# A change to a kernel

A Trainium2 kernel in raw Bass. Each change is traced through the code before it is run; then its result is given, and at the end why.

## The inputs

From the reference program:

~~~python
kernel_name = 'mk_xattn_ffn_d2_seqx_r8_6b52ad'
~~~

The reference program's inputs, by name, type and shape:

~~~text
x: float32 [8, 128, 512]
ctx_4096: float32 [8, 128, 512]
L0_xattn_Wt: float32 [128, 128]
L0_xattn_Wp: float32 [128, 128]
L0_xattn_Wg: float32 [128, 128]
L0_xattn_Wz: float32 [128, 16]
L0_xattn_gn_w: float32 [128]
L0_xattn_gn_b: float32 [128]
L0_ffn_weight_q: float32 [512, 512]
L0_ffn_fp8_scales: float32 [2048]
L0_ffn_bias: float32 [512]
L1_xattn_Wq: float32 [1536, 512]
L1_xattn_Wk: float32 [384, 512]
L1_xattn_Wv: float32 [384, 512]
L1_xattn_Wo: float32 [512, 1536]
L1_ffn_kernel: float32 [512, 512]
L1_ffn_bias: float32 [512]
~~~

## The kernel

This version passes the check below. Parts that the changes do not touch are left out, as marked.

~~~python
from contextlib import ExitStack
import concourse.bass as bass
from concourse import mybir
F32 = mybir.dt.float32
F32R = mybir.dt.float32r
BF16 = mybir.dt.bfloat16
ALU = mybir.AluOpType
ACT = mybir.ActivationFunctionType
AX = mybir.AxisListType
P = 128
B = 8
D = 512
KC = D // P
GROUPS = 8
GROUP = P // GROUPS
H, KV, HD = 16, 4, 96
G = H // KV
HQ, HKV = H * HD, KV * HD
S = 2 * P
EPS = 1e-5
SCALE = HD ** -0.5
BOUND8, BOUND16 = 127.0, 32767.0
MAGIC = 1.5 * 2.0 ** 23
PASS = 4
PASSES = B // PASS
Q_COL = 0
KV_COL = Q_COL + KC * HQ
O_COL = KV_COL + KC * 2 * HKV
W_COLS = O_COL + HQ // P * D
UNIT = 1024
UNITS = W_COLS // UNIT
KERNEL_AFTER = 9
GN_BANK = 7
KMAX_BANK, KSCALE_BANK = 2, 3
HI, LO = 0, 1
def upto(b, per, k):
    return b * per + k
def wait_apart(eng, sem, count, passed):
    eng.wait_ge(sem, count)
    eng.sem_inc(passed, 1)
class Steps:
    def __init__(self, eng, sem, b, per):
        self.eng, self.sem, self.b, self.per, self.k = eng, sem, b, per, 0
    def done(self, ins):
        self.k += 1
        ins.then_inc(self.sem, 1)
    def settle(self):
        self.eng.wait_ge(self.sem, self.k if self.per is None else upto(self.b, self.per, self.k))
    def settle_apart(self, passed):
        wait_apart(self.eng, self.sem, upto(self.b, self.per, self.k), passed)
    def end(self):
        assert self.k == self.per, (self.k, self.per)
def products(nc, out, pairs):
    last = None
    n = len(pairs)
    for i, ((lh, ll), (rh, rl)) in enumerate(pairs):
        nc.tensor.matmul(out, lh, rh, start=(i == 0), stop=False)
        nc.tensor.matmul(out, lh, rl, start=False, stop=False)
        last = nc.tensor.matmul(out, ll, rh, start=False, stop=(i == n - 1))
    return last
def build(nc, x, ctx, ctx_t, consts, l0_w, wz_t, gn, ffn_w, ffn_scales, ffn_bias, weights,
          kernel_w, kernel_bias, out):
    with ExitStack() as stack:
        def sb(name, shape, dt, where=stack):
            return where.enter_context(nc.sbuf_tensor(name, shape, dt))
        def sem(name, where=stack):
            return where.enter_context(nc.semaphore(name))
        x2_dram = nc.dram_tensor("x2_scratch", [B * P, D], F32, kind="Internal").ap()
# ... lines 69 to 77 left out
        psum = stack.enter_context(nc.psum_tensor("psum", [P, 8, D], F32))
# ... lines 79 to 82 left out
def phase1(nc, sb_in, sem_in, psum, x, ctx, consts, l0_w, wz_t, gn, ffn_w, ffn_scales, ffn_bias,
           weights, kernel_w, kernel_bias, x2_dram, w_raw, w_split, ident, ident16, kernel_q, kernel_scale,
           bias_q):
    with ExitStack() as stack:
        def sb(name, shape, dt=F32):
            return sb_in(name, shape, dt, stack)
        def sem(name):
            return sem_in(name, stack)
# ... lines 91 to 136 left out
        def group(i):
            return range(i * PASS, (i + 1) * PASS)
        def unit_on_dve(u):
            return int(u % 3 == 2)
        def unit_low(eng, e, u):
            eng.wait_ge(unit_hi, u + 1)
            low, raw, high = (w[:, u * UNIT:(u + 1) * UNIT] for w in (w_split[LO], w_raw, w_split[HI]))
            e.tensor_tensor(low, raw, high.bitcast(F32), ALU.subtract)\
                .then_inc(unit_lo[unit_on_dve(u)], 1)
        with nc.Block() as block:
            @block.sync
            def _(sp):
                def rows_in(dst, src, i, arrived):
                    for b in group(i):
                        sp.dma_start(dst[:, b, :], src[b * P:(b + 1) * P, :]).then_inc(arrived[b], 16)
# ... lines 152 to 191 left out
                def ln_root(i, sem_in_, sem_out):
                    pool.wait_ge(sem_in_, i + 1)
                    inverse_root(rstd, mv[:, i * PASS:(i + 1) * PASS, 1], i, sem_out)
                def gn_root(i):
                    pool.wait_ge(gvar_ready, i + 1)
                    inverse_root(gn_t, gvar[:, i * PASS:(i + 1) * PASS], i, gn_rstd)
                def sums(i):
                    for b in group(i):
                        pool.wait_ge(ln0_done, b + 1)
                        pool.wait_ge(c_in[b], 16)
                        nc.gpsimd.tensor_tensor(xs[:, b, :], xs[:, b, :], cs[:, b, :], ALU.add)\
                            .then_inc(sum_done, 1)
                def biases(i):
                    for b in group(i):
                        pool.wait_ge(ln1_done, b + 1)
                        nc.gpsimd.tensor_tensor(xs[:, b, :], xs[:, b, :], ffn_bias_sb[:], ALU.add)\
                            .then_inc(bias_done, 1)
                def units(first, last):
                    for u in range(first, last):
                        if not unit_on_dve(u):
                            unit_low(pool, nc.gpsimd, u)
# ... lines 213 to 228 left out
            @block.scalar
            def _(act):
                def units(first, last):
                    for u in range(first, last):
                        act.wait_ge(unit_in[u], 16)
                        cols = slice(u * UNIT, (u + 1) * UNIT)
                        nc.scalar.copy(w_split[HI][:, cols], w_raw[:, cols]).then_inc(unit_hi, 1)
                def p_copy(i):
                    for b in group(i):
                        act.wait_ge(p_mm, b + 1)
                        nc.scalar.copy(t[:, b, :], psum[:, b % PASS, :]).then_inc(p_out, 1)
                def z_copy(i):
                    for b in group(i):
                        act.wait_ge(z_mm, b + 1)
                        act.wait_ge(weighed, b + 1)
                        nc.scalar.copy(t[:, b, :], psum[:, b % PASS, :]).then_inc(z_out, 1)
                def y_normal(i):
                    act.wait_ge(gn_done, 2 * i + 2)
                    for b in group(i):
                        nc.scalar.activation(t[:, b, :], t[:, b, :], ACT.Identity, bias=gn_t[:, b:b + 1],
                                             scale=gn_s[:, b:b + 1]).then_inc(y_out, 1)
                def ln_t_copy(first, last):
                    for b in range(first, last):
                        act.wait_ge(ln_t_mm, b + 1)
                        if b >= 2:
                            act.wait_ge(ffn_mm, b - 1)
                        nc.scalar.copy(ln_t[:, b % 2], psum[:, b % 2, :].rearrange("p (k t) -> p k t", k=KC))\
                            .then_inc(ln_t_out, 1)
                act.wait_ge(wzt_mm, 1)
                nc.scalar.copy(wzt_sb[:], psum[:, 7, 0:P]).then_inc(wzt_out, 1)
                p_copy(0)
                z_copy(0)
                p_copy(1)
                y_normal(0)
                z_copy(1)
                act.wait_ge(const_in, 32)
                nc.scalar.copy(ident16[:], ident[:]).then_inc(ident16_made, 1)
                units(0, 2)
                y_normal(1)
# ... lines 268 to 281 left out
            def _(v):
                s = Steps(v, step, 0, None)
                def columns(i):
                    return slice(i * PASS, (i + 1) * PASS)
# ... lines 286 to 299 left out
                def normalise(i, sem_in_, sem_out):
                    v.wait_ge(sem_in_, i + 1)
                    for b in group(i):
                        nc.vector.tensor_scalar(t[:, b, :], xs[:, b, :], mv[:, b, 0:1], rstd[:, b:b + 1],
                                                ALU.subtract, ALU.mult).then_inc(sem_out, 1)
# ... lines 305 to 313 left out
                def z_moments(i):
                    moments(i, t, lambda b: v.wait_ge(z_out, b + 1))
                    aggregate(i, None)
                    nc.vector.tensor_copy(gn_in[:, i, 1, :], mv[:, columns(i), 0]).then_inc(gn_ready, 1)
# ... lines 318 to 330 left out
                def group_variance(i):
                    at = columns(i)
                    v.wait_ge(dev_mm, i + 1)
                    nc.vector.scalar_tensor_tensor(gvar[:, at], psum[:, GN_BANK, 2 * PASS:3 * PASS], 1.0 / GROUP,
                                                   gn_s[:, at], ALU.mult, ALU.mult).then_inc(gvar_ready, 1)
# ... lines 336 to 361 left out
                def units(first, last):
                    for u in range(first, last):
                        if unit_on_dve(u):
                            unit_low(v, nc.vector, u)
# ... lines 366 to 374 left out
                def kernel_maxima():
                    v.wait_ge(kernel_in, 16)
                    nc.vector.tensor_reduce(k_max, k_raw.rearrange("p k n -> p n k"), AX.X, ALU.max,
                                            apply_absolute_value=True).then_inc(kmax_ready, 1)
# ... lines 379 to 409 left out
                for i in range(PASSES):
                    moments(i, xs, lambda b: v.wait_ge(x_in[b], 16))
                    aggregate(i, ln0_mv)
                    normalise(i, ln0_rstd, ln0_done)
# ... lines 414 to 443 left out
                def context_weights():
                    pe.wait_ge(l0_in, 16)
                    pe.wait_ge(wz_in, 16 * GROUPS)
                    nc.tensor.matmul(psum[:, 7, 0:P], l0_sb[:, 2, :], wz_blocks[:], start=True, stop=True)\
                        .then_inc(wzt_mm, 1)
# ... lines 449 to 464 left out
                def z(i):
                    for b in group(i):
                        pe.wait_ge(p_out, b + 1)
                        nc.tensor.matmul(psum[:, b % PASS, :], wzt_sb[:], cs[:, b, :], start=True, stop=True)\
                            .then_inc(z_mm, 1)
# ... lines 470 to 477 left out
                def deviation_sums(i):
                    pe.wait_ge(dev_ready, i + 1)
                    nc.tensor.matmul(psum[:, GN_BANK, 2 * PASS:3 * PASS], group_ones[:],
                                     dev[:, i * PASS:(i + 1) * PASS], start=True, stop=True).then_inc(dev_mm, 1)
                def transpose(b):
                    pe.wait_ge(ln1_done, b + 1)
                    if b >= 2:
                        pe.wait_ge(ln_t_out, b - 1)
                    for k in range(KC):
                        ins = nc.tensor.transpose(psum[:, b % 2, k * P:(k + 1) * P],
                                                  t[:, b, k * P:(k + 1) * P], ident[:])
                    ins.then_inc(ln_t_mm, 1)
# ... lines 490 to 503 left out
                def kernel_spread():
                    pe.wait_ge(diag_ready, 1)
                    for n in range(2):
                        nc.tensor.matmul(psum[:, (KSCALE_BANK, KMAX_BANK)[n], :], k_ones, k_diag[:, n, :],
                                         start=True, stop=True).then_inc(spread, 1)
# ... lines 509 to 540 left out
def phase2(nc, sb_in, sem_in, psum, ctx_t, x2_dram, out, w_split, ident, ident16, kernel_q,
           kernel_scale, bias_q):
    with ExitStack() as stack:
        def sb(name, shape, dt=F32):
            return sb_in(name, shape, dt, stack)
        def sem(name):
            return sem_in(name, stack)
        def weight(col, k, cols, start, width):
            at = col + k * cols + start
            return [w_split[p][:, at:at + width] for p in (HI, LO)]
        hid = sb("hid", [P, 2, KC, S], F32R)
        ctx_raw = sb("ctx_raw", [P, KC, P])
# ... lines 553 to 556 left out
        xq_t = sb("xq_t", [P, KC, P], BF16)
        q_t = sb("q_t", [HD, 2, H, P], F32R)
        k_t = sb("k_t", [HD, 2, KV, S], F32R)
        val = sb("val", [P, 2, 2, HKV], F32R)
        probs = sb("probs", [P, 2, G * S])
        q_sb = probs[:].rearrange("p a n -> p (a n)")[:, 0:HQ]
        p_t = sb("p_t", [P, 2, 2, G * P], F32R)
        o_t = sb("o_t", [P, 2, KV * 3, P], F32R)
        o_move = sb("o_move", [HD, 2, P], F32R)
        neg_max = sb("neg_max", [P, 2, G])
        rsum = sb("rsum", [P, 2, G])
        rinv = sb("rinv", [P, 2, G])
        stats = sb("stats2", [P, 2, 6])
        mv = sb("mv2", [P, 2, 2])
        rstd = sb("rstd2", [P, 2])
        small = sb("small2", [P, 8])
        minus_half, var_eps = sb("minus_half2", [P, 1]), sb("var_eps2", [P, 2])
        pool_passed, dve_passed, sp_passed = sem("pool_passed2"), sem("dve_passed2"), sem("sp_passed")
        pool_ready, lat_eps, c_eps = sem("pool_ready"), sem("lat_eps"), sem("c_eps")
        ctx_in, x2n_in, x2c_in, moved, stored = (
            sem("ctx_in"), sem("x2n_in"), sem("x2c_in"), sem("moved"), sem("stored"))
        lat_step, lat_rstd, c_rstd, c_step = sem("lat_step"), sem("lat_rstd"), sem("c_rstd"), sem("c_step")
        ctx_hi, ctx_lo, lat_mm, lat_hi, lat_lo = (
            sem("ctx_hi"), sem("ctx_lo"), sem("lat_mm"), sem("lat_hi"), sem("lat_lo"))
        v_mm, v_hi, v_lo = sem("v_mm"), sem("v_hi"), sem("v_lo")
        q_mm, q_out, qt_mm, qt_hi, qt_lo = sem("q_mm"), sem("q_out"), sem("qt_mm"), sem("qt_hi"), sem("qt_lo")
        kt_mm, kt_hi, kt_lo = sem("kt_mm"), sem("kt_hi"), sem("kt_lo")
        s_mm, max_done, exp_done, inv_done, scaled = (
            sem("s_mm"), sem("max_done"), sem("exp_done"), sem("inv_done"), sem("scaled"))
        pt_mm, pt_hi, pt_lo = sem("pt_mm"), sem("pt_hi"), sem("pt_lo")
        pv_mm, o_hi, o_lo = sem("pv_mm"), sem("o_hi"), sem("o_lo")
        wo_mm, x3_done, xq_done, xqt_mm, xqt_out, y_mm, y_biased, out_step, out_done = (
            sem("wo_mm"), sem("x3_done"), sem("xq_done"), sem("xqt_mm"), sem("xqt_out"), sem("y_mm"),
            sem("y_biased"), sem("out_step"), sem("out_done"))
        S_BANK = [2, 0]
        PT_BANK = [4, 5]
        PV_BANK, WO_BANK = 6, 7
        LAT_BANK = 7
        Q_BANK = [4, 5, 6]
        QT_BANK = [0, 1, 4, 5]
        KT_BANK = [7, 4]
        V_BANK = 6
        def scores(g):
            return psum[:, S_BANK[g % 2]:S_BANK[g % 2] + 2, :].rearrange("p a (h s) -> p (a h) s", s=S)
        DOUBLE = 16 * 3 * KV
        C_STEPS, SCALED_STEP = 14, 10
        with nc.Block() as block:
            @block.sync
            def _(sp):
                def load_next(n, row):
                    sp.dma_start(x2_next[:], x2_dram[bass.ds(row, P), :]).then_inc(x2n_in, 16)
                    sp.dma_start(ctx_raw[:], ctx_t[bass.ds(n, 1), :, :].rearrange("b (k p) t -> p (b k) t", p=P))\
                        .then_inc(ctx_in, 16)
                def move(b, g):
                    sp.wait_ge(o_lo, upto(b, KV, g + 1))
                    for c in range(3):
                        sp.dma_start(o_t[HD:P, :, 3 * g + c, :].bitcast(F32),
                                     o_move[32 * c:32 * c + 32, :, :].bitcast(F32)).then_inc(moved, 16)
                def store(b, row):
                    sp.wait_ge(out_done, b + 1)
                    sp.dma_start(out[bass.ds(row, P), :], x2_cur[:]).then_inc(stored, 16)
                    wait_apart(sp, stored, upto(b, 16, 16), sp_passed)
                def batch(b, last, f):
                    def row(n):
                        return n * P if isinstance(n, int) else sp.snap(n * P)
                    this = row(b)
                    before = None if last is None else row(last)
                    following = None if f is None else row(f)
                    move(b, 0)
                    move(b, 1)
                    if f is not None:
                        sp.wait_ge(lat_mm, b + 2)
                        sp.wait_ge(ctx_lo, b + 2)
                        load_next(f, following)
                    if last is not None:
                        store(last, before)
                    sp.dma_start(x2_cur[:], x2_dram[bass.ds(this, P), :]).then_inc(x2c_in, 16)
                    move(b, 2)
                    move(b, 3)
# ... lines 636 to 655 left out
                def latent_root(n):
                    wait_apart(pool, lat_step, upto(n, 3, 2), pool_passed)
                    inverse_root(n, 0, lat_eps, lat_rstd)
                def ctx_low(n):
                    pool.wait_ge(ctx_hi, n + 1)
                    nc.gpsimd.tensor_tensor(hid[:, LO, :, 0:P], ctx_raw[:], hid[:, HI, :, 0:P].bitcast(F32),
                                            ALU.subtract).then_inc(ctx_lo, 1)
                def dense_root(b):
                    wait_apart(pool, c_step, upto(b, C_STEPS, 2), pool_passed)
                    inverse_root(b, 1, c_eps, c_rstd)
                def dense_biased(b):
                    pool.wait_ge(c_step, upto(b, C_STEPS, SCALED_STEP))
                    nc.gpsimd.tensor_tensor(work[:], work[:], bias_q[:], ALU.add).then_inc(y_biased, 1)
# ... lines 669 to 680 left out
                def project(b, f):
                    if f is not None:
                        latent_root(f)
                    if b is not None:
                        dense_root(b)
                        dense_biased(b)
                    if f is not None:
                        ctx_low(f)
                    if b is not None:
                        quantise_out(b)
# ... lines 691 to 698 left out
            def _(act):
                def ctx_high(n):
                    if not isinstance(n, int) or n >= 1:
                        act.wait_ge(v_mm, upto(n, 2, 0))
                    act.wait_ge(ctx_in, upto(n, 16, 16))
                    nc.scalar.copy(hid[:, HI, :, 0:P], ctx_raw[:]).then_inc(ctx_hi, 1)
                def lat_high(n):
                    act.wait_ge(lat_mm, n + 1)
                    nc.scalar.copy(hid[:, HI, :, P:S], psum[:, LAT_BANK, :].rearrange("p (k t) -> p k t", k=KC))\
                        .then_inc(lat_hi, 1)
                def v_high(n, c):
                    act.wait_ge(v_mm, upto(n, 2, c + 1))
                    nc.scalar.copy(val[:, HI, c, :], psum[:, V_BANK, 0:HKV]).then_inc(v_hi, 1)
                def exps(b, g):
                    act.wait_ge(max_done, upto(b, KV, g + 1))
                    if g >= 2:
                        act.wait_ge(pt_mm, upto(b, 2 * KV, 2 * g - 2))
                    for h in range(G):
                        ins = nc.scalar.activation(
                            probs[:, g % 2, h * S:(h + 1) * S], scores(g)[:, h, :], ACT.Exp,
                            bias=neg_max[:, g % 2, h:h + 1], accum_out=rsum[:, g % 2, h:h + 1])
                    ins.then_inc(exp_done, 1)
                def pt_high(b, g):
                    for c in range(2):
                        act.wait_ge(pt_mm, upto(b, 2 * KV, 2 * g + c + 1))
                        if g >= 1:
                            act.wait_ge(pv_mm, upto(b, KV, g))
                        nc.scalar.copy(p_t[:, HI, c, :], psum[:, PT_BANK[c], :]).then_inc(pt_hi, 1)
                def o_high(b, g):
                    act.wait_ge(pv_mm, upto(b, KV, g + 1))
                    if g >= 1:
                        act.wait_ge(moved, upto(b, DOUBLE, 48 * g))
                    nc.scalar.copy(o_t[0:HD, HI, 3 * g:3 * g + 3, :],
                                   psum[0:HD, PV_BANK, 0:3 * P].rearrange("p (h t) -> p h t", h=3))
                    nc.scalar.copy(o_move[:, HI, :], psum[0:HD, PV_BANK, 3 * P:4 * P]).then_inc(o_hi, 1)
                def heads(b, n):
                    pt_high(b, 0)
                    exps(b, 2)
                    exps(b, 3)
                    o_high(b, 0)
                    pt_high(b, 1)
                    if n is not None:
                        kt_high(n, 0)
                    o_high(b, 1)
                    pt_high(b, 2)
                    o_high(b, 2)
                    pt_high(b, 3)
                    o_high(b, 3)
                def q_copy(n, j):
                    act.wait_ge(q_mm, upto(n, 3, j + 1))
                    nc.scalar.mul(q_sb[:, j * D:(j + 1) * D], psum[:, Q_BANK[j], :], SCALE).then_inc(q_out, 1)
                def kt_high(n, j):
                    act.wait_ge(kt_mm, upto(n, 2, j + 1))
                    nc.scalar.copy(k_t[:, HI, 2 * j:2 * j + 2, :],
                                   psum[0:HD, KT_BANK[j], :].rearrange("p (h s) -> p h s", h=2)).then_inc(kt_hi, 1)
                def qt_high(n, g):
                    act.wait_ge(qt_mm, upto(n, KV, g + 1))
                    nc.scalar.copy(q_t[:, HI, G * g:G * g + G, :],
                                   psum[0:HD, QT_BANK[g], :].rearrange("p (h t) -> p h t", h=G)).then_inc(qt_hi, 1)
                def quantised(b):
                    act.wait_ge(xqt_mm, b + 1)
                    nc.scalar.copy(xq_t[:], psum[:, WO_BANK, :].bitcast(BF16)[:, 0:D].rearrange(
                        "p (k t) -> p k t", k=KC)).then_inc(xqt_out, 1)
                def project(n, b, f):
                    q_copy(n, 0)
                    q_copy(n, 1)
                    qt_high(n, 0)
                    q_copy(n, 2)
                    qt_high(n, 1)
                    qt_high(n, 2)
                    qt_high(n, 3)
                    v_high(n, 0)
                    if b is not None:
                        quantised(b)
                    exps(n, 0)
                    exps(n, 1)
                    kt_high(n, 1)
                    v_high(n, 1)
                    if f is not None:
                        ctx_high(f)
                        lat_high(f)
                ctx_high(0)
                lat_high(0)
                kt_high(0, 0)
                project(0, None, 1)
                with act.Fori(0, B - 2) as b:
                    heads(b, b + 1)
                    project(b + 1, b, b + 2)
                heads(B - 2, B - 1)
                project(B - 1, B - 2, None)
                heads(B - 1, None)
                quantised(B - 1)
            @block.vector
            def _(v):
                def lat_moments(n):
                    v.wait_ge(x2n_in, upto(n, 16, 16))
                    nc.vector.bn_stats(stats[:, 0, :], x2_next[:]).then_inc(lat_step, 1)
                    wait_apart(v, lat_step, upto(n, 3, 1), dve_passed)
                    nc.vector.bn_aggr(mv[:, 0, :], stats[:, 0, :]).then_inc(lat_step, 1)
                def lat_normal(n):
                    v.wait_ge(lat_rstd, n + 1)
                    nc.vector.tensor_scalar(x2_next[:], x2_next[:], mv[:, 0, 0:1], rstd[:, 0:1], ALU.subtract,
                                            ALU.mult).then_inc(lat_step, 1)
                def low(dst, src, high, sem_out):
                    nc.vector.tensor_tensor(dst, src, high.bitcast(F32), ALU.subtract).then_inc(sem_out, 1)
                def lat_low(n):
                    v.wait_ge(lat_hi, n + 1)
                    low(hid[:, LO, :, P:S], psum[:, LAT_BANK, :].rearrange("p (k t) -> p k t", k=KC),
                        hid[:, HI, :, P:S], lat_lo)
                def v_low(n, c):
                    v.wait_ge(v_hi, upto(n, 2, c + 1))
                    low(val[:, LO, c, :], psum[:, V_BANK, 0:HKV], val[:, HI, c, :], v_lo)
                def maxima(b, g):
                    v.wait_ge(s_mm, upto(b, KV, g + 1))
                    nc.vector.tensor_reduce(neg_max[:, g % 2, :], scores(g), AX.X, ALU.max, negate=True)\
                        .then_inc(max_done, 1)
                def scale_probs(b, g):
                    v.wait_ge(exp_done, upto(b, KV, g + 1))
                    nc.vector.reciprocal(rinv[:, g % 2, :], rsum[:, g % 2, :]).then_inc(inv_done, 1)
                    v.wait_ge(inv_done, upto(b, KV, g + 1))
                    for h in range(G):
                        at = probs[:, g % 2, h * S:(h + 1) * S]
                        ins = nc.vector.tensor_scalar(at, at, rinv[:, g % 2, h:h + 1], None, ALU.mult)
                    ins.then_inc(scaled, 1)
                def pt_low(b, g):
                    for c in range(2):
                        v.wait_ge(pt_hi, upto(b, 2 * KV, 2 * g + c + 1))
                        low(p_t[:, LO, c, :], psum[:, PT_BANK[c], :], p_t[:, HI, c, :], pt_lo)
                def o_low(b, g):
                    v.wait_ge(o_hi, upto(b, KV, g + 1))
                    nc.vector.tensor_tensor(
                        o_t[0:HD, LO, 3 * g:3 * g + 3, :],
                        psum[0:HD, PV_BANK, 0:3 * P].rearrange("p (h t) -> p h t", h=3),
                        o_t[0:HD, HI, 3 * g:3 * g + 3, :].bitcast(F32), ALU.subtract)
                    low(o_move[:, LO, :], psum[0:HD, PV_BANK, 3 * P:4 * P], o_move[:, HI, :], o_lo)
                def heads(b, n):
                    maxima(b, 2)
                    pt_low(b, 0)
                    maxima(b, 3)
                    scale_probs(b, 2)
                    o_low(b, 0)
                    pt_low(b, 1)
                    scale_probs(b, 3)
                    if n is not None:
                        kt_low(n, 0)
                    o_low(b, 1)
                    pt_low(b, 2)
                    o_low(b, 2)
                    pt_low(b, 3)
                    o_low(b, 3)
                def kt_low(n, j):
                    v.wait_ge(kt_hi, upto(n, 2, j + 1))
                    low(k_t[:, LO, 2 * j:2 * j + 2, :], psum[0:HD, KT_BANK[j], :].rearrange("p (h s) -> p h s", h=2),
                        k_t[:, HI, 2 * j:2 * j + 2, :], kt_lo)
                def qt_low(n, g):
                    v.wait_ge(qt_hi, upto(n, KV, g + 1))
                    low(q_t[:, LO, G * g:G * g + G, :], psum[0:HD, QT_BANK[g], :].rearrange("p (h t) -> p h t", h=G),
                        q_t[:, HI, G * g:G * g + G, :], qt_lo)
                def quantise_in(b, s, meanwhile):
                    v.wait_ge(wo_mm, b + 1)
                    v.wait_ge(x2c_in, upto(b, 16, 16))
                    nc.vector.tensor_tensor(x2_cur[:], psum[:, WO_BANK, :], x2_cur[:], ALU.add).then_inc(x3_done, 1)
                    v.wait_ge(x3_done, b + 1)
                    s.done(nc.vector.bn_stats(stats[:, 1, :], x2_cur[:]))
                    s.settle_apart(dve_passed)
                    s.done(nc.vector.bn_aggr(mv[:, 1, :], stats[:, 1, :]))
                    meanwhile()
                    v.wait_ge(c_rstd, b + 1)
                    s.done(nc.vector.tensor_scalar(work[:], x2_cur[:], mv[:, 1, 0:1], rstd[:, 1:2], ALU.subtract,
                                                   ALU.mult))
                    s.settle()
                    quant_scale(nc, s, work[:], small, 0, BOUND8)
                    s.done(nc.vector.tensor_scalar(work[:], work[:], small[:, 2:3], BOUND8, ALU.mult, ALU.min))
                    s.settle()
                    s.done(nc.vector.tensor_scalar(work[:], work[:], -BOUND8, MAGIC, ALU.max, ALU.add))
                    s.settle()
                    nc.vector.tensor_scalar(xq[:], work[:], MAGIC, None, ALU.subtract).then_inc(xq_done, 1)
                def dense_scaled(b, s):
                    v.wait_ge(y_mm, b + 1)
                    s.done(nc.vector.scalar_tensor_tensor(work[:], psum[:, WO_BANK, :], small[:, 1:2],
                                                          kernel_scale[:], ALU.mult, ALU.mult))
                def scale_out(b, s):
                    v.wait_ge(y_biased, b + 1)
                    quant_scale(nc, s, work[:], small, 4, BOUND8)
                    s.end()
                def project(n, b, f):
                    s = Steps(v, c_step, b, C_STEPS)
                    if f is not None:
                        lat_moments(f)
                        lat_normal(f)
                    if b is not None:
                        quantise_in(b, s, lambda: qt_low(n, 0))
                    else:
                        qt_low(n, 0)
                    for g in range(1, KV):
                        qt_low(n, g)
                    v_low(n, 0)
                    maxima(n, 0)
                    maxima(n, 1)
                    if b is not None:
                        dense_scaled(b, s)
                    scale_probs(n, 0)
                    if b is not None:
                        scale_out(b, s)
                    kt_low(n, 1)
                    scale_probs(n, 1)
                    v_low(n, 1)
                    if f is not None:
                        lat_low(f)
                lat_moments(0)
# ... lines 909 to 913 left out
                    heads(b, b + 1)
                    project(b + 1, b, b + 2)
                heads(B - 2, B - 1)
                project(B - 1, B - 2, None)
                heads(B - 1, None)
                s = Steps(v, c_step, B - 1, C_STEPS)
                quantise_in(B - 1, s, lambda: None)
                dense_scaled(B - 1, s)
                scale_out(B - 1, s)
            @block.tensor
            def _(pe):
                def lat_transpose(n, b):
                    pe.wait_ge(lat_step, upto(n, 3, 3))
                    if b is not None:
                        pe.wait_ge(c_step, upto(b, C_STEPS, SCALED_STEP))
                    for k in range(KC):
                        ins = nc.tensor.transpose(psum[:, LAT_BANK, k * P:(k + 1) * P],
                                                  x2_next[:, k * P:(k + 1) * P], ident[:])
                    ins.then_inc(lat_mm, 1)
                def hidden(k, at, width):
                    return [hid[:, p, k, at:at + width] for p in (HI, LO)]
                def values(n, c):
                    if c == 0:
                        pe.wait_ge(q_out, upto(n, 3, 3))
                    else:
                        pe.wait_ge(v_lo, upto(n, 2, 1))
                    products(nc, psum[:, V_BANK, 0:HKV], [
                        (hidden(k, c * P, P), weight(KV_COL, k, 2 * HKV, HKV, HKV)) for k in range(KC)])\
                        .then_inc(v_mm, 1)
                def queries(n, j):
                    products(nc, psum[:, Q_BANK[j], :], [
                        (hidden(k, P, P), weight(Q_COL, k, HQ, j * D, D)) for k in range(KC)]).then_inc(q_mm, 1)
                def keys(n, j):
                    if j == 0:
                        pe.wait_ge(lat_lo, n + 1)
                        pe.wait_ge(ctx_lo, n + 1)
                    else:
                        pe.wait_ge(qt_lo, upto(n, KV, 3))
                    for h in range(2):
                        ins = products(nc, psum[0:HD, KT_BANK[j], h * S:(h + 1) * S], [
                            (weight(KV_COL, k, 2 * HKV, (2 * j + h) * HD, HD), hidden(k, 0, S))
                            for k in range(KC)])
                    ins.then_inc(kt_mm, 1)
                def query_transpose(n, g):
                    pe.wait_ge(q_out, upto(n, 3, [1, 2, 3, 3][g]))
                    for h in range(G):
                        at = (G * g + h) * HD
                        ins = nc.tensor.transpose(psum[0:HD, QT_BANK[g], h * P:(h + 1) * P], q_sb[:, at:at + HD],
                                                  ident[:])
                    ins.then_inc(qt_mm, 1)
                def head_scores(b, g):
                    pe.wait_ge(qt_lo, upto(b, KV, g + 1))
                    if g % 2 == 0:
                        pe.wait_ge(kt_lo, upto(b, 2, g // 2 + 1))
                    if g >= 2:
                        pe.wait_ge(exp_done, upto(b, KV, g - 1))
                    for h in range(G):
                        ins = products(nc, scores(g)[:, h, :], [
                            ([q_t[:, p, G * g + h, :] for p in (HI, LO)], [k_t[:, p, g, :] for p in (HI, LO)])])
                    ins.then_inc(s_mm, 1)
                def prob_transpose(b, g):
                    pe.wait_ge(scaled, upto(b, KV, g + 1))
                    for c in range(2):
                        if g >= 1:
                            pe.wait_ge(pt_lo, upto(b, 2 * KV, 2 * (g - 1) + c + 1))
                        else:
                            pe.wait_ge([kt_lo, qt_lo][c], upto(b, [2, KV][c], [2, KV][c]))
                        for h in range(G):
                            at = h * S + c * P
                            ins = nc.tensor.transpose(psum[:, PT_BANK[c], h * P:(h + 1) * P],
                                                      probs[:, g % 2, at:at + P], ident[:])
                        ins.then_inc(pt_mm, 1)
                def attend(b, g):
                    pe.wait_ge(pt_lo, upto(b, 2 * KV, 2 * g + 2))
                    if g >= 1:
                        pe.wait_ge(o_lo, upto(b, KV, g))
                    else:
                        pe.wait_ge(v_lo, upto(b, 2, 2))
                    products(nc, psum[0:HD, PV_BANK, :], [
                        ([val[:, p, c, g * HD:(g + 1) * HD] for p in (HI, LO)], [p_t[:, p, c, :] for p in (HI, LO)])
                        for c in range(2)]).then_inc(pv_mm, 1)
                def merge(b, g):
                    pe.wait_ge(moved, upto(b, DOUBLE, 48 * (g + 1)))
                    for c in range(3):
                        oh, ol = [o_t[:, p, 3 * g + c, :] for p in (HI, LO)]
                        wh, wl = weight(O_COL, 3 * g + c, D, 0, D)
                        first, last = g == 0 and c == 0, g == KV - 1 and c == 2
                        nc.tensor.matmul(psum[:, WO_BANK, :], oh, wh, start=first, stop=False)
                        nc.tensor.matmul(psum[:, WO_BANK, :], oh, wl, start=False, stop=False)
                        ins = nc.tensor.matmul(psum[:, WO_BANK, :], ol, wh, start=False, stop=last)
                    if last:
                        ins.then_inc(wo_mm, 1)
                def heads(b, n):
                    head_scores(b, 2)
                    prob_transpose(b, 0)
                    head_scores(b, 3)
                    prob_transpose(b, 1)
                    attend(b, 0)
                    if n is not None:
                        keys(n, 0)
                    prob_transpose(b, 2)
                    attend(b, 1)
                    if n is not None:
                        pe.wait_ge(kt_lo, upto(n, 2, 1))
                    else:
                        pe.wait_ge(c_step, upto(b - 1, C_STEPS, SCALED_STEP))
                    merge(b, 0)
                    prob_transpose(b, 3)
                    attend(b, 2)
                    merge(b, 1)
                    attend(b, 3)
                def dense_transpose(b):
                    pe.wait_ge(xq_done, b + 1)
                    for k in range(KC):
                        ins = nc.tensor.transpose(psum[:, WO_BANK, :].bitcast(BF16)[:, k * P:(k + 1) * P],
                                                  xq[:, k * P:(k + 1) * P], ident16[:])
                    ins.then_inc(xqt_mm, 1)
                def dense(b):
                    pe.wait_ge(xqt_out, b + 1)
                    for k in range(KC):
                        ins = nc.tensor.matmul(psum[:, WO_BANK, :], xq_t[:, k, :], kernel_q[:, k, :], start=(k == 0),
                                               stop=(k == KC - 1))
                    ins.then_inc(y_mm, 1)
                def project(n, b, f):
                    if b is not None:
                        pe.wait_ge(pt_lo, upto(b, 2 * KV, 2 * KV))
                    queries(n, 0)
                    if b is not None:
                        merge(b, 2)
                        merge(b, 3)
                    queries(n, 1)
                    query_transpose(n, 0)
                    if b is not None:
                        pe.wait_ge(o_lo, upto(b, KV, KV))
                    queries(n, 2)
                    for g in range(1, KV):
                        query_transpose(n, g)
                    values(n, 0)
                    head_scores(n, 0)
                    if b is not None:
                        dense_transpose(b)
                    head_scores(n, 1)
                    if b is not None:
                        dense(b)
                    keys(n, 1)
                    values(n, 1)
                    if f is not None:
                        lat_transpose(f, b)
                lat_transpose(0, None)
                keys(0, 0)
                project(0, None, 1)
                with pe.Fori(0, B - 2) as b:
                    heads(b, b + 1)
                    project(b + 1, b, b + 2)
                heads(B - 2, B - 1)
                project(B - 1, B - 2, None)
                heads(B - 1, None)
                merge(B - 1, 2)
                merge(B - 1, 3)
                dense_transpose(B - 1)
                dense(B - 1)
def kernel(x, ctx_4096, L0_xattn_Wt, L0_xattn_Wp, L0_xattn_Wg, L0_xattn_Wz, L0_xattn_gn_w, L0_xattn_gn_b,
# ... lines 1076 to 1080 left out
    def chunks(w):
        return np.asarray(w).reshape(-1, P, w.shape[1])
# ... lines 1083 to 1105 left out
    args = [nc.dram_tensor(f"in_{n}", a.shape, mybir.dt.from_np(a.dtype), kind="ExternalInput").ap()
            for n, a in arrays.items()]
    out = nc.dram_tensor("out_x", (B * P, D), F32, kind="ExternalOutput").ap()
# ... lines 1109 to 1112 left out
~~~

## The check

Each version is built for the chip and then run in the instruction-level simulator with its race detector on. The run must end, and the outputs must be finite and agree with the reference within bounds. A version can fail by a data race, a semaphore race, a deadlock, NaN or inf, wrong values, a read of memory that it has not written, or a refusal by the build. The simulator fills memory that was never written with NaN and refuses most reads of bytes that still belong to an earlier tile. The race detector takes semaphore waits and drains, with what follows from them, as order. Queue order serves between TensorE's matmuls and transposes, except in the row-tile case below; on another engine it does not order a compute instruction's write after an earlier compute instruction's read, whatever the distance. It also counts as data races, when nothing orders them, two engines on one PSUM bank and 32-partition quadrant, reads included; two matmuls from different row tiles of one tiling mode into one bank and quadrant; and two Pool instructions in which different Q7 cores both read or both write the same 16 partitions, the cores being counted from each operand's start partition. A wait on an engine's compute instruction covers its earlier compute instructions. Most reads of SBUF or PSUM bytes last written under another tensor's name are refused, padding included.

## Change 1, to the kernel above

~~~diff
--- before.py
+++ after.py
@@ -562,7 +562,7 @@
         q_sb = probs[:].rearrange("p a n -> p (a n)")[:, 0:HQ]
         p_t = sb("p_t", [P, 2, 2, G * P], F32R)
         o_t = sb("o_t", [P, 2, KV * 3, P], F32R)
-        o_move = sb("o_move", [HD, 2, P], F32R)
+        o_move = sb("o_move", [HD, 2, 2, P], F32R)
         neg_max = sb("neg_max", [P, 2, G])
         rsum = sb("rsum", [P, 2, G])
         rinv = sb("rinv", [P, 2, G])
@@ -573,8 +573,8 @@
         minus_half, var_eps = sb("minus_half2", [P, 1]), sb("var_eps2", [P, 2])
         pool_passed, dve_passed, sp_passed = sem("pool_passed2"), sem("dve_passed2"), sem("sp_passed")
         pool_ready, lat_eps, c_eps = sem("pool_ready"), sem("lat_eps"), sem("c_eps")
-        ctx_in, x2n_in, x2c_in, moved, stored = (
-            sem("ctx_in"), sem("x2n_in"), sem("x2c_in"), sem("moved"), sem("stored"))
+        ctx_in, x2n_in, x2c_in, stored = sem("ctx_in"), sem("x2n_in"), sem("x2c_in"), sem("stored")
+        moved = [[sem(f"moved_{parity}{c}") for c in range(3)] for parity in range(2)]
         lat_step, lat_rstd, c_rstd, c_step = sem("lat_step"), sem("lat_rstd"), sem("c_rstd"), sem("c_step")
         ctx_hi, ctx_lo, lat_mm, lat_hi, lat_lo = (
             sem("ctx_hi"), sem("ctx_lo"), sem("lat_mm"), sem("lat_hi"), sem("lat_lo"))
@@ -592,13 +592,12 @@
         PT_BANK = [4, 5]
         PV_BANK, WO_BANK = 6, 7
         LAT_BANK = 7
-        Q_BANK = [4, 5, 6]
-        QT_BANK = [0, 1, 4, 5]
-        KT_BANK = [7, 4]
-        V_BANK = 6
+        Q_BANK = [2, 3, 0]
+        QT_BANK = [4, 5, 1, 6]
+        KT_BANK = [7, 5]
+        V_BANK = [4, 6]
         def scores(g):
             return psum[:, S_BANK[g % 2]:S_BANK[g % 2] + 2, :].rearrange("p a (h s) -> p (a h) s", s=S)
-        DOUBLE = 16 * 3 * KV
         C_STEPS, SCALED_STEP = 14, 10
         with nc.Block() as block:
             @block.sync
@@ -611,7 +610,7 @@
                     sp.wait_ge(o_lo, upto(b, KV, g + 1))
                     for c in range(3):
                         sp.dma_start(o_t[HD:P, :, 3 * g + c, :].bitcast(F32),
-                                     o_move[32 * c:32 * c + 32, :, :].bitcast(F32)).then_inc(moved, 16)
+                                     o_move[32 * c:32 * c + 32, g % 2, :, :].bitcast(F32)).then_inc(moved[g % 2][c], 16)
                 def store(b, row):
                     sp.wait_ge(out_done, b + 1)
                     sp.dma_start(out[bass.ds(row, P), :], x2_cur[:]).then_inc(stored, 16)
@@ -708,7 +707,7 @@
                         .then_inc(lat_hi, 1)
                 def v_high(n, c):
                     act.wait_ge(v_mm, upto(n, 2, c + 1))
-                    nc.scalar.copy(val[:, HI, c, :], psum[:, V_BANK, 0:HKV]).then_inc(v_hi, 1)
+                    nc.scalar.copy(val[:, HI, c, :], psum[:, V_BANK[c], 0:HKV]).then_inc(v_hi, 1)
                 def exps(b, g):
                     act.wait_ge(max_done, upto(b, KV, g + 1))
                     if g >= 2:
@@ -726,11 +725,12 @@
                         nc.scalar.copy(p_t[:, HI, c, :], psum[:, PT_BANK[c], :]).then_inc(pt_hi, 1)
                 def o_high(b, g):
                     act.wait_ge(pv_mm, upto(b, KV, g + 1))
-                    if g >= 1:
-                        act.wait_ge(moved, upto(b, DOUBLE, 48 * g))
+                    if g >= 2:
+                        for c in range(3):
+                            act.wait_ge(moved[g % 2][c], upto(b, 32, 16))
                     nc.scalar.copy(o_t[0:HD, HI, 3 * g:3 * g + 3, :],
                                    psum[0:HD, PV_BANK, 0:3 * P].rearrange("p (h t) -> p h t", h=3))
-                    nc.scalar.copy(o_move[:, HI, :], psum[0:HD, PV_BANK, 3 * P:4 * P]).then_inc(o_hi, 1)
+                    nc.scalar.copy(o_move[:, g % 2, HI, :], psum[0:HD, PV_BANK, 3 * P:4 * P]).then_inc(o_hi, 1)
                 def heads(b, n):
                     pt_high(b, 0)
                     exps(b, 2)
@@ -739,10 +739,14 @@
                     pt_high(b, 1)
                     if n is not None:
                         kt_high(n, 0)
+                    pt_high(b, 2)
                     o_high(b, 1)
-                    pt_high(b, 2)
+                    if n is not None:
+                        q_copy(n, 0)
+                    pt_high(b, 3)
                     o_high(b, 2)
-                    pt_high(b, 3)
+                    if n is not None:
+                        q_copy(n, 1)
                     o_high(b, 3)
                 def q_copy(n, j):
                     act.wait_ge(q_mm, upto(n, 3, j + 1))
@@ -760,11 +764,9 @@
                     nc.scalar.copy(xq_t[:], psum[:, WO_BANK, :].bitcast(BF16)[:, 0:D].rearrange(
                         "p (k t) -> p k t", k=KC)).then_inc(xqt_out, 1)
                 def project(n, b, f):
-                    q_copy(n, 0)
-                    q_copy(n, 1)
                     qt_high(n, 0)
+                    qt_high(n, 1)
                     q_copy(n, 2)
-                    qt_high(n, 1)
                     qt_high(n, 2)
                     qt_high(n, 3)
                     v_high(n, 0)
@@ -780,6 +782,8 @@
                 ctx_high(0)
                 lat_high(0)
                 kt_high(0, 0)
+                q_copy(0, 0)
+                q_copy(0, 1)
                 project(0, None, 1)
                 with act.Fori(0, B - 2) as b:
                     heads(b, b + 1)
@@ -807,7 +811,7 @@
                         hid[:, HI, :, P:S], lat_lo)
                 def v_low(n, c):
                     v.wait_ge(v_hi, upto(n, 2, c + 1))
-                    low(val[:, LO, c, :], psum[:, V_BANK, 0:HKV], val[:, HI, c, :], v_lo)
+                    low(val[:, LO, c, :], psum[:, V_BANK[c], 0:HKV], val[:, HI, c, :], v_lo)
                 def maxima(b, g):
                     v.wait_ge(s_mm, upto(b, KV, g + 1))
                     nc.vector.tensor_reduce(neg_max[:, g % 2, :], scores(g), AX.X, ALU.max, negate=True)\
@@ -830,7 +834,7 @@
                         o_t[0:HD, LO, 3 * g:3 * g + 3, :],
                         psum[0:HD, PV_BANK, 0:3 * P].rearrange("p (h t) -> p h t", h=3),
                         o_t[0:HD, HI, 3 * g:3 * g + 3, :].bitcast(F32), ALU.subtract)
-                    low(o_move[:, LO, :], psum[0:HD, PV_BANK, 3 * P:4 * P], o_move[:, HI, :], o_lo)
+                    low(o_move[:, g % 2, LO, :], psum[0:HD, PV_BANK, 3 * P:4 * P], o_move[:, g % 2, HI, :], o_lo)
                 def heads(b, n):
                     maxima(b, 2)
                     pt_low(b, 0)
@@ -841,10 +845,10 @@
                     scale_probs(b, 3)
                     if n is not None:
                         kt_low(n, 0)
+                    pt_low(b, 2)
                     o_low(b, 1)
-                    pt_low(b, 2)
+                    pt_low(b, 3)
                     o_low(b, 2)
-                    pt_low(b, 3)
                     o_low(b, 3)
                 def kt_low(n, j):
                     v.wait_ge(kt_hi, upto(n, 2, j + 1))
@@ -854,7 +858,7 @@
                     v.wait_ge(qt_hi, upto(n, KV, g + 1))
                     low(q_t[:, LO, G * g:G * g + G, :], psum[0:HD, QT_BANK[g], :].rearrange("p (h t) -> p h t", h=G),
                         q_t[:, HI, G * g:G * g + G, :], qt_lo)
-                def quantise_in(b, s, meanwhile):
+                def quantise_in(b, s):
                     v.wait_ge(wo_mm, b + 1)
                     v.wait_ge(x2c_in, upto(b, 16, 16))
                     nc.vector.tensor_tensor(x2_cur[:], psum[:, WO_BANK, :], x2_cur[:], ALU.add).then_inc(x3_done, 1)
@@ -862,7 +866,6 @@
                     s.done(nc.vector.bn_stats(stats[:, 1, :], x2_cur[:]))
                     s.settle_apart(dve_passed)
                     s.done(nc.vector.bn_aggr(mv[:, 1, :], stats[:, 1, :]))
-                    meanwhile()
                     v.wait_ge(c_rstd, b + 1)
                     s.done(nc.vector.tensor_scalar(work[:], x2_cur[:], mv[:, 1, 0:1], rstd[:, 1:2], ALU.subtract,
                                                    ALU.mult))
@@ -886,12 +889,12 @@
                     if f is not None:
                         lat_moments(f)
                         lat_normal(f)
+                    qt_low(n, 0)
+                    qt_low(n, 1)
                     if b is not None:
-                        quantise_in(b, s, lambda: qt_low(n, 0))
-                    else:
-                        qt_low(n, 0)
-                    for g in range(1, KV):
-                        qt_low(n, g)
+                        quantise_in(b, s)
+                    qt_low(n, 2)
+                    qt_low(n, 3)
                     v_low(n, 0)
                     maxima(n, 0)
                     maxima(n, 1)
@@ -917,7 +920,7 @@
                 project(B - 1, B - 2, None)
                 heads(B - 1, None)
                 s = Steps(v, c_step, B - 1, C_STEPS)
-                quantise_in(B - 1, s, lambda: None)
+                quantise_in(B - 1, s)
                 dense_scaled(B - 1, s)
                 scale_out(B - 1, s)
             @block.tensor
@@ -933,14 +936,13 @@
                 def hidden(k, at, width):
                     return [hid[:, p, k, at:at + width] for p in (HI, LO)]
                 def values(n, c):
-                    if c == 0:
-                        pe.wait_ge(q_out, upto(n, 3, 3))
-                    else:
-                        pe.wait_ge(v_lo, upto(n, 2, 1))
-                    products(nc, psum[:, V_BANK, 0:HKV], [
+                    pe.wait_ge(qt_lo, upto(n, KV, [1, 4][c]))
+                    products(nc, psum[:, V_BANK[c], 0:HKV], [
                         (hidden(k, c * P, P), weight(KV_COL, k, 2 * HKV, HKV, HKV)) for k in range(KC)])\
                         .then_inc(v_mm, 1)
-                def queries(n, j):
+                def queries(n, j, b):
+                    if b is not None:
+                        pe.wait_ge(exp_done, upto(b, KV, [3, 3, 4][j]))
                     products(nc, psum[:, Q_BANK[j], :], [
                         (hidden(k, P, P), weight(Q_COL, k, HQ, j * D, D)) for k in range(KC)]).then_inc(q_mm, 1)
                 def keys(n, j):
@@ -948,21 +950,25 @@
                         pe.wait_ge(lat_lo, n + 1)
                         pe.wait_ge(ctx_lo, n + 1)
                     else:
-                        pe.wait_ge(qt_lo, upto(n, KV, 3))
+                        pe.wait_ge(qt_lo, upto(n, KV, 2))
                     for h in range(2):
                         ins = products(nc, psum[0:HD, KT_BANK[j], h * S:(h + 1) * S], [
                             (weight(KV_COL, k, 2 * HKV, (2 * j + h) * HD, HD), hidden(k, 0, S))
                             for k in range(KC)])
                     ins.then_inc(kt_mm, 1)
-                def query_transpose(n, g):
+                def query_transpose(n, g, b):
                     pe.wait_ge(q_out, upto(n, 3, [1, 2, 3, 3][g]))
+                    if b is not None and g <= 1:
+                        pe.wait_ge(pt_lo, upto(b, 2 * KV, 2 * KV))
+                    elif b is not None and g == 3:
+                        pe.wait_ge(o_lo, upto(b, KV, KV))
                     for h in range(G):
                         at = (G * g + h) * HD
                         ins = nc.tensor.transpose(psum[0:HD, QT_BANK[g], h * P:(h + 1) * P], q_sb[:, at:at + HD],
                                                   ident[:])
                     ins.then_inc(qt_mm, 1)
                 def head_scores(b, g):
-                    pe.wait_ge(qt_lo, upto(b, KV, g + 1))
+                    pe.wait_ge(qt_lo, upto(b, KV, [1, 3, 3, 4][g]))
                     if g % 2 == 0:
                         pe.wait_ge(kt_lo, upto(b, 2, g // 2 + 1))
                     if g >= 2:
@@ -977,7 +983,7 @@
                         if g >= 1:
                             pe.wait_ge(pt_lo, upto(b, 2 * KV, 2 * (g - 1) + c + 1))
                         else:
-                            pe.wait_ge([kt_lo, qt_lo][c], upto(b, [2, KV][c], [2, KV][c]))
+                            pe.wait_ge([v_lo, kt_lo][c], upto(b, 2, [1, 2][c]))
                         for h in range(G):
                             at = h * S + c * P
                             ins = nc.tensor.transpose(psum[:, PT_BANK[c], h * P:(h + 1) * P],
@@ -993,8 +999,8 @@
                         ([val[:, p, c, g * HD:(g + 1) * HD] for p in (HI, LO)], [p_t[:, p, c, :] for p in (HI, LO)])
                         for c in range(2)]).then_inc(pv_mm, 1)
                 def merge(b, g):
-                    pe.wait_ge(moved, upto(b, DOUBLE, 48 * (g + 1)))
                     for c in range(3):
+                        pe.wait_ge(moved[g % 2][c], upto(b, 32, 16 * (g // 2 + 1)))
                         oh, ol = [o_t[:, p, 3 * g + c, :] for p in (HI, LO)]
                         wh, wl = weight(O_COL, 3 * g + c, D, 0, D)
                         first, last = g == 0 and c == 0, g == KV - 1 and c == 2
@@ -1014,13 +1020,16 @@
                     prob_transpose(b, 2)
                     attend(b, 1)
                     if n is not None:
-                        pe.wait_ge(kt_lo, upto(n, 2, 1))
+                        queries(n, 0, b)
                     else:
                         pe.wait_ge(c_step, upto(b - 1, C_STEPS, SCALED_STEP))
-                    merge(b, 0)
+                        merge(b, 0)
                     prob_transpose(b, 3)
                     attend(b, 2)
-                    merge(b, 1)
+                    if n is not None:
+                        queries(n, 1, b)
+                    else:
+                        merge(b, 1)
                     attend(b, 3)
                 def dense_transpose(b):
                     pe.wait_ge(xq_done, b + 1)
@@ -1035,19 +1044,18 @@
                                                stop=(k == KC - 1))
                     ins.then_inc(y_mm, 1)
                 def project(n, b, f):
+                    query_transpose(n, 0, b)
                     if b is not None:
-                        pe.wait_ge(pt_lo, upto(b, 2 * KV, 2 * KV))
-                    queries(n, 0)
+                        pe.wait_ge(kt_lo, upto(n, 2, 1))
+                        merge(b, 0)
+                        merge(b, 1)
+                    query_transpose(n, 1, b)
                     if b is not None:
                         merge(b, 2)
                         merge(b, 3)
-                    queries(n, 1)
-                    query_transpose(n, 0)
-                    if b is not None:
-                        pe.wait_ge(o_lo, upto(b, KV, KV))
-                    queries(n, 2)
-                    for g in range(1, KV):
-                        query_transpose(n, g)
+                    queries(n, 2, b)
+                    query_transpose(n, 2, b)
+                    query_transpose(n, 3, b)
                     values(n, 0)
                     head_scores(n, 0)
                     if b is not None:
@@ -1061,6 +1069,8 @@
                         lat_transpose(f, b)
                 lat_transpose(0, None)
                 keys(0, 0)
+                queries(0, 0, None)
+                queries(0, 1, None)
                 project(0, None, 1)
                 with pe.Fori(0, B - 2) as b:
                     heads(b, b + 1)
~~~

### Trace

1. Hunks in order.
- `o_move` becomes [HD, 2, 2, P], with a slot axis `g % 2`.
- `moved` becomes six semaphores, `[parity][c]`, and `DOUBLE` goes.
- Banks: Q [2,3,0], QT [4,5,1,6], KT [7,5], V [4,6].
- `move` and `o_high` use the slot and the new semaphores; `v_high` and `v_low` use `V_BANK[c]`.
- ACT `heads` puts `pt_high` 2 and 3 before `o_high` 1 and 2 and takes in `q_copy(n,0)` and `q_copy(n,1)`. `project` and the prologue are reordered to match.
- DVE `heads` is reordered likewise. `qt_low` 0 and 1 run before `quantise_in`, 2 and 3 after it.
- PE: new waits in `values`, `queries`, `keys`, `query_transpose`, `head_scores`, `prob_transpose` and `merge`. Queries 0 and 1 move into `heads`, and all four merges into `project`, except in the last batch.

2. Space: `o_move` grows from 1024 to 2048 bytes per partition. `w_split` is 2·15360·4 = 122880. The identities, `kernel_q` (bf16), `kernel_scale` and `bias_q`, at their natural shapes, are 512+256+4096+2048+2048 = 8960. Then hid 8192, ctx_raw 2048, the row buffers x2_next, x2_cur and work 6144, xq and xq_t 2048, q_t 16384, k_t 8192, val 6144, probs 8192, p_t 8192, o_t 12288, o_move 2048. Running total: 211712. Small tensors padded to 32 bytes add about 320, giving 212032 against about 208 KiB, or about 212,800. It fits by about 800 bytes. Some declarations are left out (`build` and lines 553 to 556), so their shapes are taken from use.

3. Shapes: `o_move[32 * c:32 * c + 32, g % 2, :, :]` is [32, 2, 128], as is `o_t[HD:P, :, 3*g+c, :]`. `o_move[:, g % 2, HI, :]` is [96, 128], matching the PSUM slice. Each new matmul target stays within one bank.

4. `q_sb` overlays `probs`. Columns 0:1024 are slot 0 and 1024:1536 lie in slot 1. Can `q_copy(n,0)` in `heads` destroy probabilities of group 2? ACT first runs `pt_high(b,2)`, which waits `pt_mm` for 8b+5 and 8b+6, so both transposes of slot 0 are done. They followed `scaled`, hence DVE's writes too. `q_copy(n,1)` is later still. `q_copy(n,2)` writes slot 1 after `pt_high(b,3)`, which waited 8b+8. Group 3 is therefore consumed.

5. Other direction: `exps(n,0)` overwrites q columns 0:1024. It waits `max_done`, from `s_mm` of `head_scores(n,0)`, which PE issues after all four `query_transpose` calls. Reads end at columns 384, 768, 1152 and 1536, and the `q_out` waits 1,2,3,3 cover 512, 1024 and 1536.

6. Banks 2 and 3: scores(b,2) are read by DVE, then ACT. `queries(n,0)` and `queries(n,1)` wait `exp_done` 4b+3, which is exps(b,2). `head_scores(n,0)` rewrites both banks after PE waited `q_out` 3n+3 in transpose 2. Does its lower `qt_lo` wait of 1 matter? It reads only q_t heads 0 to 3, which count 1 covers.

7. Banks 0 and 1: `queries(n,2)` waits `exp_done` 4b+4. `query_transpose(n,2)` has no bank wait of its own; bank 1 held scores(b,3), and the same 4b+4 was awaited just before on PE. `head_scores(n,1)` waits `qt_lo` 4n+3, so `qt_low(n,2)` has left bank 1, and `q_out` 3n+3 frees bank 0. `head_scores(b,3)` waits `exp_done` 4b+2.

8. Bank 4: PT until `pt_lo` 8b+8, awaited by query transpose 0. `values(n,0)` waits `qt_lo` 4n+1. `prob_transpose(n,0)` c=0 waits `v_lo` 2n+1. Bank 5: transpose 1 has the same `pt_lo` wait, `keys(n,1)` waits `qt_lo` 4n+2, and the c=1 transpose waits `kt_lo` 2n+2. Bank 6: transpose 3 waits `o_lo` 4b+4, `values(n,1)` waits `qt_lo` 4n+4, and `attend(n,0)` waits `v_lo` 2n+2. In each case the low part comes after the ACT read of the same bank, so both readers are covered.

9. Bank 7: `keys(n,0)` waits `lat_lo`. Merges come after `pe.wait_ge(kt_lo, upto(n, 2, 1))`. Then `wo_mm`, `quantise_in`, `xq_done`, transpose, `xqt_out`, `dense`, and `c_step` 14b+10 before `lat_transpose`. In the last batch, `heads(7,None)` waits `c_step` for batch 6 before `merge(7,0)`. No overlap appears.

10. `o_move` reuse: slot 0 at g=2 waits `moved[0][c]` ≥ 32b+16 for all three c; g=3 does so on parity 1. At g=0 and g=1 there is no wait. Can ACT overwrite slot 0 while `move(b-1,2)` still reads it? PE's `merge(b-1,2)` waits `moved[0][c]` ≥ 32b, and merge 3 waits the same for parity 1. `query_transpose(b,2)` follows both on PE, and ACT's `qt_high(b,2)` waits its `qt_mm` before `o_high(b,0)`. This chain also covers the old `o_t` reads. DVE's LO write follows `o_hi`. For b=0 no earlier reader exists.

11. `moved` counts: each semaphore gets 16 from g<2 and 16 from g≥2, 32 per batch. For b=0, merges 0 and 1 wait 16, merges 2 and 3 wait 32; for b=3, 112 and 128; for b=7, 240 and 256. The Trainium skill's DMA page warns that two DMAs in flight on one semaphore let partial increments meet a wait. `move(b,2)` waits `o_lo` 4b+3, after `o_high(b,2)` waited the first DMA's full count, so two never overlap. `move(b+1,0)` follows the merge waits by step 10. A late `merge(b,0)` wait may see a larger count, but its 16 was completed by the first DMA alone.

12. Early `queries` read hid's latent half; `keys(n,0)` on PE already waited `lat_lo` n+1. `ctx_high(f)` waits both `v_mm` of the previous batch, later than every query. `lat_high(f)` follows `lat_mm`, behind the values.

13. Deadlock in `heads`: PE runs scores2, pt0, scores3, pt1, att0, keys, pt2, att1, q0, pt3, att2, q1, att3. ACT's `pt_high(b,2)` needs `pv_mm` 4b+2. Attend 1 needs `pt_lo` 4b+4 and `o_lo` 4b+1, both earlier on DVE. `pt_high(b,3)` needs attend 2, which needs `pt_lo` 4 groups ahead? The count is 8b+6, with `o_lo` 4b+2. The attend 1 count is likewise 8b+4, correcting the figure just given. DVE supplies 8b+6 by `pt_low` 2 and then `o_low` 1, before `pt_low` 3. `o_high(b,2)` needs `move(b,0)`, already released. `o_high(b,3)` needs `move(b,1)`, issued before SP's load and store waits.

14. Deadlock in `project`: merges 2 and 3 need SP past `store(b-1)`, whose `out_done` depends on the previous project only. DVE's `quantise_in` waits `wo_mm`; PE reaches merge 3 needing only `q_out` 3n+2 and `pt_lo` 8b+8. PE's `dense_transpose` sits behind scores 0, needing `qt_lo` 4n+1, already given. `head_scores(n,1)` needs 4n+3 after `quantise_in`, which does not wait on it. ACT's `quantised` comes before `exps`, and `dense_scaled` finds `y_mm`. The cycle stays open. The prologue runs q0 and q1 on PE and ACT in matching order.

15. Left-out bodies (`inverse_root`, `quant_scale`, `quantise_out`) are not judged. The riskiest new access is the unguarded write of `o_move` slots by `o_high(b,0)` and `o_high(b,1)`, closed by `pe.wait_ge(moved[g % 2][c], ...)` in merges 2 and 3 and then `act.wait_ge(qt_mm, ...)` in `qt_high(b,2)`. No fault was found; the narrow space margin is the main residue. The forecast is a pass.

Verdict before the run: it passes the check (chance of passing: 88 in 100).

### Result

The version passed the check.

## Why change 1 passed

A near version failed with a semaphore race:

~~~text
SemaphoreRace: Activation (I-1171) waits for semaphore $189 moved >= 48, which can be met by SP (I-785) (incremented it to 16), SP (I-786) (incremented it to 32), SP (I-787) (incremented it to 48) and also by SP (I-789) (incremented it to 64), SP (I-790) (incremented it to 80), SP (I-791) (incremented it to 96): on hardware the wait may pass after either.
~~~

From that version to this one:

~~~diff
--- before.py
+++ after.py
@@ -574,6 +574,6 @@
         pool_passed, dve_passed, sp_passed = sem("pool_passed2"), sem("dve_passed2"), sem("sp_passed")
         pool_ready, lat_eps, c_eps = sem("pool_ready"), sem("lat_eps"), sem("c_eps")
-        ctx_in, x2n_in, x2c_in, moved, stored = (
-            sem("ctx_in"), sem("x2n_in"), sem("x2c_in"), sem("moved"), sem("stored"))
+        ctx_in, x2n_in, x2c_in, stored = sem("ctx_in"), sem("x2n_in"), sem("x2c_in"), sem("stored")
+        moved = [[sem(f"moved_{parity}{c}") for c in range(3)] for parity in range(2)]
         lat_step, lat_rstd, c_rstd, c_step = sem("lat_step"), sem("lat_rstd"), sem("c_rstd"), sem("c_step")
         ctx_hi, ctx_lo, lat_mm, lat_hi, lat_lo = (
@@ -599,5 +599,4 @@
         def scores(g):
             return psum[:, S_BANK[g % 2]:S_BANK[g % 2] + 2, :].rearrange("p a (h s) -> p (a h) s", s=S)
-        DOUBLE = 16 * 3 * KV
         C_STEPS, SCALED_STEP = 14, 10
         with nc.Block() as block:
@@ -612,5 +611,5 @@
                     for c in range(3):
                         sp.dma_start(o_t[HD:P, :, 3 * g + c, :].bitcast(F32),
-                                     o_move[32 * c:32 * c + 32, g % 2, :, :].bitcast(F32)).then_inc(moved, 16)
+                                     o_move[32 * c:32 * c + 32, g % 2, :, :].bitcast(F32)).then_inc(moved[g % 2][c], 16)
                 def store(b, row):
                     sp.wait_ge(out_done, b + 1)
@@ -728,5 +727,6 @@
                     act.wait_ge(pv_mm, upto(b, KV, g + 1))
                     if g >= 2:
-                        act.wait_ge(moved, upto(b, DOUBLE, 48 * (g - 1)))
+                        for c in range(3):
+                            act.wait_ge(moved[g % 2][c], upto(b, 32, 16))
                     nc.scalar.copy(o_t[0:HD, HI, 3 * g:3 * g + 3, :],
                                    psum[0:HD, PV_BANK, 0:3 * P].rearrange("p (h t) -> p h t", h=3))
@@ -1001,5 +1001,5 @@
                 def merge(b, g):
                     for c in range(3):
-                        pe.wait_ge(moved, upto(b, DOUBLE, 48 * g + 16 * (c + 1)))
+                        pe.wait_ge(moved[g % 2][c], upto(b, 32, 16 * (g // 2 + 1)))
                         oh, ol = [o_t[:, p, 3 * g + c, :] for p in (HI, LO)]
                         wh, wl = weight(O_COL, 3 * g + c, D, 0, D)
~~~

The easiest place to break was the `o_move` reuse. With two slots, `o_high(b, 1)` no longer waits for `move(b, 0)`, so the DMAs of `move(b, 0)` and `move(b, 1)` can be in flight together. The near version counted both on one `moved`. At b=0, g=2, `48 * (g - 1)` is 48: the message says it can be met by increments to 16, 32, 48 and also by those to 64, 80, 96, which match the three DMAs of g=0 and of g=1.

Here each DMA uses `moved[g % 2][c]`. For b=0, `moved[0][c]` gets 16 from g=0 and its next 16 only from g=2. That second DMA waits for `o_lo` of g=2, behind `o_high(b, 2)`, which has waited for all three at `upto(b, 32, 16)`. Across batches, `merge` 2 and 3 wait for `32 * b + 32`, and PE's later `query_transpose` leads to ACT's `qt_mm` wait before the next `o_high`. So every threshold has one set of increments.

The deciding rule is stated by the message and by the Trainium skill's DMA page: completions of two DMAs in flight together on one semaphore can fill each other's count, so a wait that counts only one of them needs that one on its own semaphore.

On a chip. No chip run of this version is shown, and a pass in the simulator leaves that open.

The trace in hindsight. Step 11 decided it: two DMAs on one of the six semaphores never overlap, with step 10 carrying the order across batches. Its counts recompute: 112 and 128 for b=3, 240 and 256 for b=7.

Step 14 is false in "needing only `q_out` 3n+2 and `pt_lo` 8b+8": PE also waits for `kt_lo` 2n+1 and, in the merges, for `moved` at 32b+16 and 32b+32. These are met without `quantise_in`, so no cycle follows.

Step 13's "`pt_lo` 4b+4" was corrected there to 8b+4.

Step 2 rested on left-out declarations; the pass settles that the kernel fits. Step 14 did not follow Pool's `c_rstd`, and step 15 left the body of `inverse_root` unjudged; the pass settles that this schedule ends in the simulator.

To carry over. When a staging buffer fed to DMAs gains a second slot, check whether the removed wait was what kept a DMA that a wait does not count from being in flight, on the same completion semaphore, with those it counts, and recount each threshold per slot and per chunk.
